# A change to a kernel

A Trainium2 kernel in Tile. Each change is traced through the code before it is run; then its result is given, and at the end why.

## The reference

~~~python
import numpy as np
import jax
import jax.numpy as jnp
def _softmax(x, axis=-1):
    return jax.nn.softmax(x, axis=axis)
def _gelu(x):
    return jax.nn.gelu(x, approximate=True)
def _silu(x):
    return jax.nn.silu(x)
def _sigmoid(x):
    return jax.nn.sigmoid(x)
def _layernorm(x, axis=-1, eps=1e-05):
    m = jnp.mean(x, axis=axis, keepdims=True)
    v = jnp.var(x, axis=axis, keepdims=True)
    return (x - m) / jnp.sqrt(v + eps)
def _scatter_add(tgt, idx, src, axis=0):
    return tgt.at[idx].add(src)
def _segment_sum(src, seg, n):
    return jax.ops.segment_sum(src, seg, n)
kernel_name = 'mk_flamingo_gated_d1_seqx_r4_e39b7e'
def setup_inputs(seed: int=0):
    np.random.seed(seed)
    _w = jnp.asarray
    def _rec_inputs():
        import jax
        import jax.numpy as jnp
        _rk = jax.random.key(seed)
        x = -0.000929 + 1 * jax.random.normal(jax.random.fold_in(_rk, 1), (8, 512, 256), jnp.float32)
        _lenS = 512 - jax.random.randint(jax.random.fold_in(_rk, 7), (8,), 0, max(1, 512 // 4) + 1, jnp.int32)
        _lenS2 = 1601 - jax.random.randint(jax.random.fold_in(_rk, 8), (8,), 0, max(1, 1601 // 4) + 1, jnp.int32)
        _ctx_1024P = jax.random.normal(jax.random.fold_in(_rk, 11), (8, 16, 256), jnp.float32)
        _ctx_1024c = jax.random.dirichlet(jax.random.fold_in(_rk, 511), 0.3 * jnp.ones((16,), jnp.float32), (8, 1601))
        _ctx_1024t = jnp.einsum('bsk,bkd->bsd', _ctx_1024c, _ctx_1024P)
        _ctx_1024t = _ctx_1024t * jax.lax.rsqrt(jnp.mean(jnp.square(_ctx_1024t)) + 1e-12) * 0.953939
        ctx_1024 = -1.52775e-05 + 0.999936 * (_ctx_1024t + 0.3 * jax.random.normal(jax.random.fold_in(_rk, 611), (8, 1601, 256), jnp.float32))
        _g = jax.random.normal(jax.random.fold_in(_rk, 9001), (2, 1), jnp.float32)
        _g = jnp.sign(_g) * jnp.maximum(jnp.abs(_g), 1.0) + (_g == 0) * 1.0
        g_xattn = _g[0]
        g_ffn = _g[1]
        return (x, ctx_1024, g_xattn, g_ffn)
    x, ctx_1024, g_xattn, g_ffn = _rec_inputs()
    def _L0_xattn_setup():
        import jax, jax.numpy as jnp
        import numpy as np
        B, N, L, D, H = (8, 128, 1024, 256, 16)
        key = jax.random.key(seed)
        ks = jax.random.split(key, 7)
        s = 1.0 / np.sqrt(D)
        return {'q': jax.random.normal(ks[0], (B, N, D), dtype=jnp.float32), 'k': jax.random.normal(ks[1], (B, L, D), dtype=jnp.float32), 'v': jax.random.normal(ks[2], (B, L, D), dtype=jnp.float32), 'Wq': jax.random.normal(ks[3], (D, D), dtype=jnp.float32) * s, 'Wk': jax.random.normal(ks[4], (D, D), dtype=jnp.float32) * s, 'Wv': jax.random.normal(ks[5], (D, D), dtype=jnp.float32) * s, 'Wo': jax.random.normal(ks[6], (D, D), dtype=jnp.float32) * s}
    _L0_xattn_all = _L0_xattn_setup()
    _L0_xattn_in = {k: v for k, v in _L0_xattn_all.items() if k in ('Wq', 'Wk', 'Wv', 'Wo')}
    del _L0_xattn_all
    def _L0_ffn_setup():
        import jax, jax.numpy as jnp
        import numpy as np
        N_EXPERTS = 8
        TOP_K = 2
        key = jax.random.key(seed)
        k1, k2, k3, k4 = jax.random.split(key, 4)
        B, T, C, H, E = (2, 512, 256, 1024, N_EXPERTS)
        x = jax.random.normal(k1, (B, T, C), dtype=jnp.float32)
        router_w = jax.random.normal(k2, (E, C), dtype=jnp.float32) * 0.02
        w1 = jax.random.normal(k3, (E, C, H), dtype=jnp.float32) * (1.0 / np.sqrt(C))
        w2 = jax.random.normal(k4, (E, H, C), dtype=jnp.float32) * (1.0 / np.sqrt(H))
        return {'x': x, 'router_w': router_w, 'w1': w1, 'w2': w2}
    _L0_ffn_all = _L0_ffn_setup()
    _L0_ffn_in = {k: v for k, v in _L0_ffn_all.items() if k in ('router_w', 'w1', 'w2')}
    del _L0_ffn_all
    return {'x': x, 'ctx_1024': ctx_1024, 'g_xattn': g_xattn, 'g_ffn': g_ffn, 'L0_xattn_Wq': _L0_xattn_in['Wq'], 'L0_xattn_Wk': _L0_xattn_in['Wk'], 'L0_xattn_Wv': _L0_xattn_in['Wv'], 'L0_xattn_Wo': _L0_xattn_in['Wo'], 'L0_ffn_router_w': _L0_ffn_in['router_w'], 'L0_ffn_w1': _L0_ffn_in['w1'], 'L0_ffn_w2': _L0_ffn_in['w2']}
def reference(x, ctx_1024, g_xattn, g_ffn, L0_xattn_Wq, L0_xattn_Wk, L0_xattn_Wv, L0_xattn_Wo, L0_ffn_router_w, L0_ffn_w1, L0_ffn_w2):
    import jax
    import jax.numpy as jnp
    def _L0_xattn_ref(q, k, v, Wq, Wk, Wv, Wo):
        import jax, jax.numpy as jnp
        import numpy as np
        B, N, L, D, H = (8, 128, 1024, 256, 16)
        Bq, Nq, Dm = q.shape
        Lk = k.shape[1]
        Hh = H
        Dh = Dm // Hh
        scale = Dm ** (-0.5)
        qh = (q @ Wq.T).reshape(Bq, Nq, Hh, Dh).transpose(0, 2, 1, 3)
        kh = (k @ Wk.T).reshape(Bq, Lk, Hh, Dh).transpose(0, 2, 1, 3)
        vh = (v @ Wv.T).reshape(Bq, Lk, Hh, Dh).transpose(0, 2, 1, 3)
        attn = jnp.einsum('bhnc,bhlc->bhnl', qh * scale, kh)
        attn = jax.nn.softmax(attn, axis=2)
        attn = attn / jnp.sum(attn, axis=-1, keepdims=True)
        out = jnp.einsum('bhnl,bhlc->bhnc', attn, vh)
        out = out.transpose(0, 2, 1, 3).reshape(Bq, Nq, Dm)
        return out @ Wo.T
    def _L0_ffn_ref(x, router_w, w1, w2):
        import jax, jax.numpy as jnp
        import numpy as np
        N_EXPERTS = 8
        TOP_K = 2
        B, T, C = x.shape
        E = N_EXPERTS
        xf = x.reshape(-1, C)
        logits = jnp.einsum('nc,ec->ne', xf, router_w)
        probs = jax.nn.softmax(logits, axis=-1)
        top_w, top_i = jax.lax.top_k(probs, TOP_K)
        top_w = top_w / jnp.sum(top_w, axis=-1, keepdims=True)
        comb = jnp.einsum('nk,nke->ne', top_w, jax.nn.one_hot(top_i, E, dtype=xf.dtype))
        h = jax.nn.gelu(jnp.einsum('nc,ech->enh', xf, w1), approximate=False)
        y = jnp.einsum('enh,ehc->enc', h, w2)
        out = jnp.einsum('ne,enc->nc', comb, y)
        return out.reshape(B, T, C)
    x = x + jnp.tanh(g_xattn[0]) * _L0_xattn_ref(_layernorm(x, axis=-1), ctx_1024, ctx_1024, L0_xattn_Wq, L0_xattn_Wk, L0_xattn_Wv, L0_xattn_Wo)
    x = x + jnp.tanh(g_ffn[0]) * _L0_ffn_ref(_layernorm(x, axis=-1), L0_ffn_router_w, L0_ffn_w1, L0_ffn_w2)
    return x
_drawn_inputs = setup_inputs
def setup_inputs(seed=0):
    import zlib
    import numpy as np
    out = dict(_drawn_inputs(seed))
    spreads = {}
    factors = {}
    for name, (base, spread) in spreads.items():
        noise = np.random.default_rng([zlib.crc32(name.encode()), seed]).standard_normal(out[name].shape)
        drawn = base * np.exp(spread * noise) if base else spread * noise
        out[name] = jnp.asarray(drawn.astype(out[name].dtype))
    for name, factor in factors.items():
        out[name] = (out[name] * factor).astype(out[name].dtype)
    return out
~~~

## The kernel

This version passes the check below.

~~~python
from contextlib import ExitStack
import concourse.bass as bass
import concourse.tile as tile
from concourse import mybir
from concourse._compat import with_exitstack
F32 = mybir.dt.float32
F32R = mybir.dt.float32r
I32 = mybir.dt.int32
U32 = mybir.dt.uint32
AF = mybir.ActivationFunctionType
ALU = mybir.AluOpType
AX = mybir.AxisListType
PS = bass.MemoryType.PSUM
DR = bass.MemoryType.DRAM
N, D, L, H, DH = 512, 256, 1601, 16, 16
E, HID = 8, 1024
NLT = 13
LP = 1602
CH = [(0, 384), (384, 384), (768, 384), (1152, 450)]
AHEAD = 3
BLK = 256
EPS = 1e-5
class Ordered:
    def __init__(self, tc, eng):
        self._tc, self._eng, self._last = tc, eng, None
    def pin(self):
        new, kind = [], self._eng.engine
        for i in reversed(self._tc.nc.cur_bb.bb.instructions):
            if i.engine == kind:
                if i.name == self._last:
                    break
                new.append(i)
            if len(new) > 24:
                break
        dep = mybir.DependencyInfo(mybir.DependencyClass.NoSync, mybir.DependencyReason.DATA)
        for i in reversed(new):
            if self._last is not None:
                self._tc.add_manual_dep(i, self._last, dep, reason="program order")
            self._last = i.name
    def __getattr__(self, name):
        f = getattr(self._eng, name)
        def g(*a, **k):
            r = f(*a, **k)
            self.pin()
            return r
        return g
@with_exitstack
def gated_xattn_moe(ctx: ExitStack, tc, x, ctxT, g1, g2, wqT, wkT, wvT, woT, rwT, w1, w2, cmat, crow, out):
    nc = tc.nc
    pe, ve, ac, po, sp = (Ordered(tc, e) for e in (nc.tensor, nc.vector, nc.scalar, nc.gpsimd, nc.sync))
    B = x.shape[0]
    T = B * N
    CAP = T
    NROW = E * CAP + BLK
    NBLK = (2 * T + E * (BLK - 1)) // BLK
    xnt = nc.dram_tensor("xn_table", (T + 128, D), F32).ap()
    lst = nc.dram_tensor("slot_list", (NROW, 2), I32).ap()
    const = ctx.enter_context(tc.tile_pool(name="const", bufs=1))
    actx = ExitStack()
    w = actx.enter_context(tc.tile_pool(name="w", bufs=1))
    dpool = actx.enter_context(tc.tile_pool(name="dscr", bufs=2, space=DR))
    cpool = actx.enter_context(tc.tile_pool(name="ctx", bufs=2))
    kstp = actx.enter_context(tc.tile_pool(name="kst", bufs=2))
    ktp = actx.enter_context(tc.tile_pool(name="kt", bufs=4))
    xp = actx.enter_context(tc.tile_pool(name="xp", bufs=1))
    sm = actx.enter_context(tc.tile_pool(name="sm", bufs=4))
    ep = actx.enter_context(tc.tile_pool(name="ep", bufs=3))
    sps = actx.enter_context(tc.tile_pool(name="sps", bufs=3, space=PS))
    avp = actx.enter_context(tc.tile_pool(name="avp", bufs=1, space=PS))
    mps = actx.enter_context(tc.tile_pool(name="mps", bufs=1, space=PS))
    XT, CT = {}, {}
    def load_x(b):
        xt = xp.tile([128, 4, D], F32, name=f"x{b}", tag="x")
        sp.dma_start(out=xt, in_=x[b].rearrange("(t p) d -> p t d", p=128))
        XT[b] = xt
    def load_ct(b, c):
        o, n = CH[c]
        ct = cpool.tile([128, 2, 450], F32, name=f"ct{b}_{c}", tag="ct")
        sp.dma_start(out=ct[:, :, 0:n], in_=ctxT[b].rearrange("(k p) l -> p k l", p=128)[:, :, o:o + n])
        CT[b, c] = ct
    ws = {}
    def load_w(nm, src, tmp=None):
        t = xp.tile([128, 2, D], F32, name="w" + nm, tag=tmp) if tmp else w.tile([128, 2, D], F32, name="w" + nm)
        sp.dma_start(out=t, in_=src.rearrange("(k p) f -> p k f", p=128))
        ws[nm] = t
    load_ct(0, 0)
    load_w("k", wkT, "an")
    load_w("v", wvT, "xnT2")
    load_ct(0, 1)
    load_x(0)
    ident = const.tile([128, 128], F32, name="ident")
    sp.dma_start(out=ident, in_=cmat[0])
    load_w("q", wqT)
    upper = const.tile([128, 128], F32, name="upper")
    sp.dma_start(out=upper, in_=cmat[1])
    rows = const.tile([128, 3, 64], F32, name="rows")
    sp.dma_start(out=rows, in_=crow)
    tg = const.tile([128, 2], F32, name="tg")
    sp.dma_start(out=tg[:, 0:1], in_=g1.rearrange("(a b) -> a b", a=1).to_broadcast([128, 1]))
    sp.dma_start(out=tg[:, 1:2], in_=g2.rearrange("(a b) -> a b", a=1).to_broadcast([128, 1]))
    load_w("o", woT)
    rw = w.tile([128, 2, E], F32, name="rw")
    sp.dma_start(out=rw, in_=rwT.rearrange("(k p) e -> p k e", p=128))
    iota8 = rows[:, 0, 0:E]
    ebase = rows[:, 1, 0:E]
    iotab = rows[:, 2, 0:NBLK]
    pidf = rows[:, 0, 63:64]
    mhalf = const.tile([128, 4], F32, name="mhalf")
    po.memset(mhalf, -0.5)
    ones = const.tile([128, 128], F32, name="ones")
    cum = const.tile([128, E], F32, name="cum")
    NV = 3
    qzs, vxs, vps = [], [], []
    for i in range(4):
        t = w.tile([128, 4, N], F32R, name=f"qz{i}")
        qzs.append(t)
    for i in range(2):
        t = w.tile([128, NLT, H, DH + 1], F32, name=f"vx{i}")
        vxs.append(t)
    for i in range(NV):
        t = w.tile([128, 4, 32], F32, name=f"vp{i}")
        vps.append(t)
    def zero_q(i):
        ve.memset(qzs[i].rearrange("p a n -> p (a n)").bitcast(F32), 0.0)
    def setup_rest():
        blank = xp.tile([128, 4, D], F32, name="blank", tag="an")
        z = blank[:, 3, :]
        po.memset(z, 0.0)
        li = blank.rearrange("p a d -> p (a d)")[:, 0:NROW // 64].bitcast(I32).rearrange("p (a c) -> p a c", c=2)
        ve.memset(li.rearrange("p a c -> p (a c)"), 0)
        ve.tensor_scalar(li[:, :, 0], li[:, :, 0], pidf, float(T), ALU.add, ALU.add)
        sp.dma_start(out=lst.rearrange("(a p) c -> p a c", p=128), in_=li)
        sp.dma_start(out=xnt[T:T + 128, :], in_=z)
        sp.dma_start(out=out[T:T + 128, :], in_=z)
    def misc(name):
        t = mps.tile([128, 512], F32, name=name, tag="misc")
        return t
    def ln_stats(src, nm):
        st = sm.tile([128, 4, 6], F32, name="st" + nm, tag="st", bufs=2)
        mv = sm.tile([128, 4, 2], F32, name="mv" + nm, tag="mv", bufs=2)
        for t in range(4):
            ve.bn_stats(st[:, t, :], src[:, t, :])
            if t:
                ve.bn_aggr(mv[:, t - 1, :], st[:, t - 1, :])
            yield "ev", 0.4
        ve.bn_aggr(mv[:, 3, :], st[:, 3, :])
        return mv
    def ln_apply(mv, src, dst, nm, gap=1):
        rs = sm.tile([128, 4], F32, name="rs" + nm, tag="rs", bufs=2)
        ng = sm.tile([128, 4], F32, name="nm" + nm, tag="nmn", bufs=2)
        po.tensor_scalar(rs, mv[:, :, 1], EPS, None, ALU.add)
        po.tensor_scalar(ng, mv[:, :, 0], -1.0, None, ALU.mult)
        yield "wait", gap
        po.tensor_tensor(rs, rs, mhalf, ALU.pow)
        for t in range(4):
            yield "wait", gap
            po.tensor_scalar(dst[:, t, :], src[:, t, :], ng[:, t:t + 1], rs[:, t:t + 1], ALU.add, ALU.mult)
        yield "wait", gap
    def transposed(src, dst, nm):
        for k in range(2):
            yield "pe", 0.5
            ps = misc(f"{nm}_{k}")
            for t in range(4):
                pe.transpose(ps[:, 128 * t:128 * t + 128], src[:, t, 128 * k:128 * k + 128], ident)
            yield "ev", 0.6
            ve.tensor_copy(dst[:, k, :], ps)
    class Lane:
        def __init__(self):
            self.q, self.req, self.ready, self.at = [], None, 0, -1
    posts, preps, back = Lane(), Lane(), Lane()
    lock = [None]
    def advance(lane):
        while lane.q:
            try:
                lane.req = next(lane.q[0])
                return
            except StopIteration:
                lane.q.pop(0)
                lane.req = None
    def add(lane, g):
        lane.q.append(g)
        if lane.req is None:
            advance(lane)
    evac_at = [-1]
    dve = [0.0]
    def fill(slot, pe_left, ev_rate):
        dve[0] = min(dve[0] + ev_rate, 0.6)
        moved = True
        while moved:
            moved = False
            for lane in ([lock[0], back] if lock[0] else [posts, preps, back]):
                if lane.req is None or lane.ready > slot:
                    continue
                kind, c = lane.req
                if kind == "wait":
                    lane.ready = slot + c
                    advance(lane)
                    moved = True
                    break
                if kind == "until":
                    if not c():
                        continue
                    advance(lane)
                    moved = True
                    break
                if kind == "pe" and pe_left >= c and evac_at[0] < slot:
                    pe_left -= c
                    advance(lane)
                    lane.at = slot
                    lock[0] = lane
                    moved = True
                    break
                if kind in ("ev", "ea") and (kind == "ea" or dve[0] > 0) and lane.at < slot:
                    if kind == "ev":
                        dve[0] -= c
                    advance(lane)
                    if lock[0] is lane:
                        lock[0] = None
                        evac_at[0] = slot
                    moved = True
                    break
    open_splits = [0]
    def split_store(src, dst, n, dram):
        po.tensor_scalar(dst[:, 0, 0:n], src[:, 0:n], 1.0, 0.0, ALU.mult, ALU.add)
        yield "wait", 1
        po.tensor_tensor(dst[:, 1, 0:n], src[:, 0:n], dst[:, 0, 0:n].bitcast(F32), ALU.subtract)
        open_splits[0] -= 1
        yield "wait", 2
        sp.dma_start(out=dram, in_=dst[:, :, 0:n].bitcast(F32))
    def stage(b, nm, ps, n, scale, dram):
        if b == 0:
            qs = kstp.tile([128, 2, N], F32R, name="s" + nm, tag="kst")
            if scale == 1.0:
                ac.copy(qs[:, 0, 0:n], ps[:, 0:n])
                ve.tensor_tensor(qs[:, 1, 0:n], ps[:, 0:n], qs[:, 0, 0:n].bitcast(F32), ALU.subtract)
            else:
                ac.activation(qs[:, 0, 0:n], ps[:, 0:n], AF.Copy, scale=scale)
                ve.scalar_tensor_tensor(qs[:, 1, 0:n], ps[:, 0:n], scale, qs[:, 0, 0:n].bitcast(F32), ALU.mult, ALU.subtract)
            sp.dma_start(out=dram, in_=qs[:, :, 0:n].bitcast(F32))
        else:
            qr = kstp.tile([128, N], F32, name="r" + nm, tag="kraw")
            ac.activation(qr[:, 0:n], ps[:, 0:n], AF.Copy, scale=scale)
            qs = kstp.tile([128, 2, N], F32R, name="s" + nm, tag="kst")
            open_splits[0] += 1
            add(back, split_store(qr, qs, n, dram))
    def split_ct(b, c, gap):
        n = CH[c][1]
        ct = CT.pop((b, c))
        cs = cpool.tile([128, 2, 2, 450], F32R, name=f"cs{b}_{c}", tag="cs")
        if not gap:
            ac.copy(cs[:, 0, :, 0:n], ct[:, :, 0:n])
            ve.tensor_tensor(cs[:, 1, :, 0:n], ct[:, :, 0:n], cs[:, 0, :, 0:n].bitcast(F32), ALU.subtract)
        else:
            for k in range(2):
                yield "wait", gap
                po.tensor_scalar(cs[:, 0, k, 0:n], ct[:, k, 0:n], 1.0, 0.0, ALU.mult, ALU.add)
                yield "wait", gap
                po.tensor_tensor(cs[:, 1, k, 0:n], ct[:, k, 0:n], cs[:, 0, k, 0:n].bitcast(F32), ALU.subtract)
        yield "wait", gap
        CS[b, c] = cs
    CS = {}
    KD, QD = {}, {}
    def prep_q(b):
        xt = XT[b]
        yield "ev", 0.4
        mv = yield from ln_stats(xt, f"a{b}")
        yield from ln_apply(mv, xt, xt, f"a{b}", 1 if b else 0)
        xnT = xp.tile([128, 2, N], F32, name=f"xnT{b}", tag="xnT")
        yield from transposed(xt, xnT, f"tp{b}")
        qd = dpool.tile([2, D, N], F32, name=f"qd{b}", tag="qd")
        for m in range(2):
            yield "pe", 0.9
            ps = misc(f"qp{b}_{m}")
            for k in range(2):
                if k:
                    yield "pe", 0.9
                pe.matmul(ps, ws["q"][:, k, 128 * m:128 * m + 128], xnT[:, k, :], start=k == 0, stop=k == 1)
            yield "until", lambda: open_splits[0] < 2
            yield "ea", 0.5
            stage(b, f"q{b}_{m}", ps, N, -1.0 / 16.0, qd[:, 128 * m:128 * m + 128, :].rearrange("a p n -> p a n"))
        QD[b] = qd
    TERMS = ((0, 0), (0, 1), (1, 0))
    def prep_kv(b):
        kds = []
        for m in range(2):
            kd = dpool.tile([2, 128, L], F32, name=f"kd{b}_{m}", tag=f"kd{m}")
            kds.append(kd)
        vx = vxs[b % 2]
        for c, (o, n) in enumerate(CH):
            if b == 0:
                if c + 1 < len(CH) and (b, c + 1) not in CT:
                    load_ct(b, c + 1)
                drain(split_ct(b, c, 0))
            yield "until", lambda: (b, c) in CS
            cs = CS.pop((b, c))
            if b > 0 and c + 1 < len(CH):
                if c + 2 < len(CH):
                    load_ct(b, c + 2)
                add(back, split_ct(b, c + 1, 1))
            for m in range(2):
                yield "pe", 0.95
                ps = misc(f"kp{b}_{c}_{m}")
                i = 0
                for k in range(2):
                    for a, d in TERMS:
                        pe.matmul(ps[:, 0:n], ws["ks"][:, a, k, 128 * m:128 * m + 128], cs[:, d, k, 0:n], start=i == 0, stop=i == 5)
                        i += 1
                yield "until", lambda: open_splits[0] < 2
                yield "ea", 0.4
                w_ = min(n, L - o)
                stage(b, f"k{b}_{c}_{m}", ps, w_, 1.0, kds[m][:, :, o:o + w_].rearrange("a p l -> p a l"))
            lts = list(range(o // 128, (o + n - 2) // 128 + 1))
            for g in range(0, len(lts), 2):
                sub = lts[g:g + 2]
                ps = None
                for u, lt in enumerate(sub):
                    lo, r = 128 * lt - o, min(128, L - 128 * lt)
                    yield "pe", 0.7
                    if ps is None:
                        ps = misc(f"vq{b}_{lt}")
                    i = 0
                    for k in range(2):
                        for a, d in TERMS:
                            pe.matmul(ps[0:r, 256 * u:256 * u + 256], cs[:, d, k, lo:lo + r], ws["vs"][:, a, k, :], start=i == 0, stop=i == 5)
                            i += 1
                rs = [min(128, L - 128 * lt) for lt in sub]
                if len(set(rs)) == 1:
                    groups = [(0, sub[0], len(sub), rs[0])]
                else:
                    groups = [(u, lt, 1, rs[u]) for u, lt in enumerate(sub)]
                yield "ev", 0.6
                for u, lt, q, r in groups:
                    ve.tensor_copy(vx[0:r, lt:lt + q, :, 0:DH], ps[0:r, 256 * u:256 * (u + q)].rearrange("p (s h d) -> p s h d", s=q, d=DH))
        KD[b, 0], KD[b, 1] = kds
    def prep(b):
        if (b, 0) not in CT:
            load_x(b)
            load_ct(b, 0)
            load_ct(b, 1)
            yield "wait", 12
        add(back, split_ct(b, 0, 1))
        yield from prep_q(b)
        if b + 1 < B:
            load_x(b + 1)
        yield from prep_kv(b)
        if b + 1 < B:
            load_ct(b + 1, 0)
            load_ct(b + 1, 1)
    KT = {}
    def load_heads(b, hg):
        kt = ktp.tile([128, 2, L], F32R, name=f"kt{b}_{hg}", tag="kt")
        qz = qzs[hg]
        kd, qd = KD[b, hg // 2], QD[b]
        f0 = 64 * (hg % 2)
        for par in range(2):
            for r in range(4):
                p0 = 64 * par + 16 * r
                s = kd[r // 2, f0:f0 + 64, :].rearrange("(p a d) l -> a d p l", p=2, a=2)[par]
                sp.dma_start(out=kt[p0:p0 + 16, :, :].bitcast(F32), in_=s)
                s = qd[r % 2, 64 * hg:64 * hg + 64, :].rearrange("(p a d) n -> a d p n", p=2, a=2)[par]
                sp.dma_start(out=qz[p0:p0 + 16].rearrange("q (p a) n -> q a p n", a=2)[:, par].bitcast(F32), in_=s)
        KT[b, hg] = kt
    AN = {}
    open_av = [0]
    scattered = [False]
    def save_av(b, hg, a):
        avs = sm.tile([128, N], F32, name=f"avs{b}_{hg}", tag="avs", bufs=1)
        ac.copy(avs, a)
        open_av[0] += 1
        return post_hg(b, hg, avs)
    def post_hg(b, hg, avs):
        yield "wait", 1
        if hg == 0:
            an = xp.tile([128, 4, D], F32, name=f"an{b}", tag="an")
            AN[b] = an
        yield "pe", 0.5
        ps = misc(f"avt{b}_{hg}")
        for t in range(4):
            pe.transpose(ps[:, 128 * t:128 * t + 128], avs[:, 128 * t:128 * t + 128], ident)
        open_av[0] -= 1
        v = ps.rearrange("p (t j c) -> p t j c", t=4, j=4)
        yield "ev", 0.6
        rd = sm.tile([128, 4, 4], F32, name=f"rd{b}_{hg}", tag="rd", bufs=2)
        ve.reciprocal(rd, v[:, :, :, DH])
        ve.tensor_tensor(AN[b][:, :, 64 * hg:64 * hg + 64].rearrange("p t (j d) -> p t j d", d=DH), v[:, :, :, 0:DH],
                         rd.unsqueeze(3).to_broadcast([128, 4, 4, DH]), ALU.mult)
        if hg == 3:
            yield "wait", 1
            yield from post(b)
    def post(b):
        an = AN[b]
        x1 = xp.tile([128, 4, D], F32, name=f"x1{b}", tag="x1")
        sp.dma_start(out=x1, in_=x[b].rearrange("(t p) d -> p t d", p=128))
        anT = xp.tile([128, 2, N], F32, name=f"anT{b}", tag="xnT2")
        yield from transposed(an, anT, f"at{b}")
        yield "wait", 1
        for g in range(2):
            ps = None
            for i in range(2):
                t = 2 * g + i
                yield "pe", 0.9
                if ps is None:
                    ps = misc(f"op{b}_{g}")
                for k in range(2):
                    pe.matmul(ps[:, 256 * i:256 * i + 256], anT[:, k, 128 * t:128 * t + 128], ws["o"][:, k, :], start=k == 0, stop=k == 1)
            yield "ev", 0.6
            ve.scalar_tensor_tensor(x1[:, 2 * g:2 * g + 2, :].rearrange("p a d -> p (a d)"), ps, tg[:, 0:1],
                                    x1[:, 2 * g:2 * g + 2, :].rearrange("p a d -> p (a d)"), ALU.mult, ALU.add)
        yield "ev", 0.4
        mv = yield from ln_stats(x1, f"f{b}")
        sp.dma_start(out=out[N * b:N * b + N, :].rearrange("(t p) d -> p t d", p=128), in_=x1)
        xn = xp.tile([128, 4, D], F32, name=f"xm{b}", tag="an")
        yield from ln_apply(mv, x1, xn, f"f{b}")
        sp.dma_start(out=xnt[N * b:N * b + N, :].rearrange("(t p) d -> p t d", p=128), in_=xn)
        xnT = xp.tile([128, 2, N], F32, name=f"xmT{b}", tag="xnT2")
        yield from transposed(xn, xnT, f"xt{b}")
        yield "wait", 1
        yield "pe", 0.9
        ps = misc(f"lg{b}")
        for t in range(4):
            for k in range(2):
                pe.matmul(ps[:, E * t:E * t + E], xnT[:, k, 128 * t:128 * t + 128], rw[:, k, :], start=k == 0, stop=k == 1)
        yield "ev", 0.1
        lg = sm.tile([128, 4, E], F32, name=f"lgs{b}", tag="lg", bufs=1)
        ve.tensor_copy(lg.rearrange("p t e -> p (t e)"), ps[:, 0:4 * E])
        yield "ev", 0.6
        mx = sm.tile([128, 4, 8], F32, name=f"mx{b}", tag="mx", bufs=1)
        ix = sm.tile([128, 4, 8], U32, name=f"ix{b}", tag="ix", bufs=1)
        for t in range(4):
            ve.max(mx[:, t, :], lg[:, t, :])
            ve.max_index(ix[:, t, :], mx[:, t, :], lg[:, t, :])
        ee = sm.tile([128, 4], F32, name=f"ee{b}", tag="ee", bufs=2)
        po.tensor_tensor(ee, mx[:, :, 1], mx[:, :, 0], ALU.subtract)
        yield "ev", 0.4
        ixf = sm.tile([128, 2, 4], F32, name=f"ixf{b}", tag="ixf", bufs=2)
        ve.tensor_copy(ixf, ix[:, :, 0:2].rearrange("p t k -> p k t"))
        oh = sm.tile([128, 2, 4, E], F32, name=f"oh{b}", tag="oh", bufs=1)
        for k in range(2):
            ve.tensor_tensor(oh[:, k], iota8.unsqueeze(1).to_broadcast([128, 4, E]),
                             ixf[:, k, :].unsqueeze(2).to_broadcast([128, 4, E]), ALU.is_equal)
        ac.activation(ee, ee, AF.Exp)
        wt = sm.tile([128, 2, 4], F32, name=f"wt{b}", tag="wt", bufs=2)
        po.tensor_scalar(wt[:, 0, :], ee, 1.0, None, ALU.add)
        ms = sm.tile([128, 4, E], F32, name=f"ms{b}", tag="ms", bufs=1)
        po.tensor_tensor(ms, oh[:, 0], oh[:, 1], ALU.add)
        cs = sm.tile([128, 4, E], F32, name=f"cs{b}", tag="cs", bufs=1)
        for t in range(4):
            po.tensor_copy(cs[:, t, :], cum)
            po.tensor_tensor(cum, cum, ms[:, t, :], ALU.add)
        yield "wait", 2
        yield "pe", 0.9
        ps = misc(f"rk{b}")
        for t in range(4):
            pe.matmul(ps[:, E * t:E * t + E], upper, ms[:, t, :], start=True, stop=False)
            pe.matmul(ps[:, E * t:E * t + E], ones, cs[:, t, :], start=False, stop=True)
        yield "ev", 0.3
        rk = sm.tile([128, 4, E], F32, name=f"rks{b}", tag="rk", bufs=1)
        ve.tensor_tensor(rk, ps[:, 0:4 * E].rearrange("p (t e) -> p t e", e=E), ebase.unsqueeze(1).to_broadcast([128, 4, E]), ALU.add)
        ve.reciprocal(wt[:, 0, :], wt[:, 0, :])
        for k in range(2):
            po.tensor_tensor(oh[:, k], oh[:, k], rk, ALU.mult)
        yield "wait", 1
        yield "ev", 0.3
        df = sm.tile([128, 2, 4], F32, name=f"df{b}", tag="df", bufs=2)
        ve.tensor_reduce(df, oh, AX.X, ALU.add)
        di = sm.tile([128, 8], I32, name=f"di{b}", tag="di", bufs=2)
        ve.tensor_copy(di, df.rearrange("p k t -> p (k t)"))
        po.tensor_tensor(wt[:, 1, :], ee, wt[:, 0, :], ALU.mult)
        en = sm.tile([128, 8, 2], I32, name=f"en{b}", tag="en", bufs=2)
        po.tensor_scalar(en[:, :, 1].bitcast(F32), wt.rearrange("p k t -> p (k t)"), tg[:, 1:2], None, ALU.mult)
        for t in range(4):
            po.tensor_scalar(en[:, t::4, 0], pidf.to_broadcast([128, 2]), float(N * b + 128 * t), None, ALU.add)
        for i in range(8):
            yield "wait", 2
            sc = po.indirect_dma_start(out=lst, out_offset=bass.IndirectOffsetOnAxis(di[:, i:i + 1], 0),
                                       in_=en[:, i, :], in_offset=None, bounds_check=NROW - 1, oob_is_err=False)
            if scattered[0]:
                tc.declare_no_dep(sc.ins, group="slots", reason="every row of the list is written by one scatter")
            tc.add_to_no_dep_group("slots", sc.ins)
            scattered[0] = True
    def drain(g):
        for _ in g:
            pass
    for nm in ("k", "v"):
        t = w.tile([128, 2, 2, D], F32R, name=f"w{nm}s")
        ac.copy(t[:, 0], ws[nm])
        ve.tensor_tensor(t[:, 1], ws[nm], t[:, 0].bitcast(F32), ALU.subtract)
        ws[nm + "s"] = t
    for t in vps:
        po.memset(t.rearrange("p a n -> p (a n)"), 0.0)
    for t in vxs:
        po.memset(t[:, :, :, DH], 1.0)
    po.memset(cum, 0.0)
    po.memset(ones, 1.0)
    ac.activation(tg, tg, AF.Tanh)
    zero_q(0)
    drain(prep_q(0))
    zero_q(1)
    drain(prep_kv(0))
    load_heads(0, 0)
    load_heads(0, 1)
    zero_q(2)
    zero_q(3)
    load_heads(0, 2)
    load_heads(0, 3)
    setup_rest()
    its = [(b, hg, lt) for b in range(B) for hg in range(4) for lt in range(NLT)]
    NP = 2 * len(its)
    S, ET, RC, NM = {}, {}, {}, {}
    av = [None]
    todo = [(b, hg) for b in range(1, B) for hg in range(4)]
    s_done = set()
    def rows_of(lt):
        return min(128, L - 128 * lt)
    def emit_s(p):
        if p >= NP:
            return
        b, hg, lt = its[p // 2]
        pr = p % 2
        r = rows_of(lt)
        s = sps.tile([128, 2, N], F32, name=f"s{p}", tag="s")
        S[p] = s
        for h in range(2):
            pe.matmul(s[0:r, h, :], KT[b, hg][:, pr, 128 * lt:128 * lt + r], qzs[hg][:, 2 * pr + h, :], start=True, stop=True)
        if lt == NLT - 1 and pr == 1:
            s_done.add((b, hg))
    def emit_max(p):
        if p >= NP:
            return
        r = rows_of(its[p // 2][2])
        nm = sm.tile([128, 2], F32, name=f"nm{p}", tag="nm")
        ve.tensor_reduce(nm[0:r], S[p][0:r], AX.X, ALU.min)
        NM[p] = nm
    def emit_av(it):
        b, hg, lt = its[it]
        r = rows_of(lt)
        if lt == 0:
            a = avp.tile([128, N], F32, name=f"av{it}", tag="av")
            av[0] = a
        e = ET.pop(it)
        for j in range(4):
            pe.matmul(av[0][32 * j:32 * j + 32, :], vps[it % NV][0:r, j, :], e[0:r, j, :], start=lt == 0, stop=lt == NLT - 1)
    for p in range(AHEAD):
        emit_s(p)
    emit_max(0)
    emit_max(1)
    ended = None
    for p in range(NP):
        if p % 104 == 104 - AHEAD - 8 and p + 104 < NP:
            q = p
            if preps.req: print("FORCE", p, posts.req, preps.req, len(preps.q))
            while preps.req or back.req:
                fill(q, 9.0, 9.0)
                q += 1
        it, pr = p // 2, p % 2
        b, hg, lt = its[it]
        r = rows_of(lt)
        emit_max(p + 2)
        if pr == 0:
            e = ep.tile([128, 4, N], F32, name=f"e{it}", tag="e")
            ET[it] = e
            rc = sm.tile([128, 4], F32, name=f"rc{it}", tag="rc")
            RC[it] = rc
        s, nm = S.pop(p), NM.pop(p)
        rc = RC[it]
        for h in range(2):
            j = 2 * pr + h
            ac.activation(ET[it][0:r, j, :], s[0:r, h, :], AF.Exp, bias=nm[0:r, h:h + 1], scale=-1.0, accum_out=rc[0:r, j:j + 1])
        if pr == 1:
            ve.reciprocal(rc[0:r], rc[0:r])
            po.tensor_tensor(vps[it % NV][0:r, :, 0:DH + 1], vxs[b % 2][0:r, lt, 4 * hg:4 * hg + 4, :],
                             rc[0:r].unsqueeze(2).to_broadcast([r, 4, DH + 1]), ALU.mult)
        if ended is not None:
            q = p
            while open_av[0]:
                fill(q, 9.0, 9.0)
                q += 1
            add(posts, save_av(*ended))
            ended = None
        emit_s(p + AHEAD)
        if pr == 0 and it > 0:
            emit_av(it - 1)
            if lt == 0:
                ended = (*its[it - 1][:2], av[0])
        if hg == 0 and lt == 1 and pr == 0 and b + 1 < B:
            add(preps, prep(b + 1))
        fill(p, 0.95 if pr == 1 else 0.0, 0.22)
        while todo:
            b2, h2 = todo[0]
            if (b2 > 0 and (b2 - 1, h2) not in s_done) or (b2, h2 // 2) not in KD or b2 not in QD:
                break
            todo.pop(0)
            print("load", p, b2, h2)
            load_heads(b2, h2)
    emit_av(len(its) - 1)
    add(posts, save_av(*its[-1][:2], av[0]))
    p = NP
    while posts.req or preps.req or back.req:
        fill(p, 9.0, 9.0)
        p += 1
    actx.close()
    fctx = ExitStack()
    fc = fctx.enter_context(tc.tile_pool(name="fc", bufs=1))
    wp = fctx.enter_context(tc.tile_pool(name="fw", bufs=2))
    fp = fctx.enter_context(tc.tile_pool(name="fp", bufs=2))
    tps = fctx.enter_context(tc.tile_pool(name="tps", bufs=2, space=PS))
    hps = fctx.enter_context(tc.tile_pool(name="hps", bufs=3, space=PS))
    yps = fctx.enter_context(tc.tile_pool(name="yps", bufs=2, space=PS))
    ps = tps.tile([128, 512], F32, name="cnt", tag="t")
    pe.matmul(ps[:, 0:E], ones, cum, start=True, stop=True)
    ci = fc.tile([128, E], I32, name="ci")
    ve.tensor_scalar(ci, ps[:, 0:E], float(BLK - 1), None, ALU.add)
    ve.tensor_scalar(ci, ci, 8, None, ALU.arith_shift_right)
    nb = fc.tile([128, E], F32, name="nb")
    ve.tensor_copy(nb, ci)
    cb = fc.tile([128, E], F32, name="cb")
    ve.tensor_copy(cb[:, 0:1], nb[:, 0:1])
    for e in range(1, E):
        ve.tensor_tensor(cb[:, e:e + 1], cb[:, e - 1:e], nb[:, e:e + 1], ALU.add)
    be = fc.tile([128, NBLK], F32, name="be")
    bs = fc.tile([128, NBLK], F32, name="bs")
    tmp = fc.tile([128, NBLK], F32, name="tmp")
    ve.memset(be, 0.0)
    ve.memset(bs, 0.0)
    for e in range(E):
        ve.tensor_scalar(tmp, iotab, cb[:, e:e + 1], None, ALU.is_ge)
        ve.tensor_tensor(be, be, tmp, ALU.add)
        ve.scalar_tensor_tensor(bs, tmp, nb[:, e:e + 1], bs, ALU.mult, ALU.add)
    ve.tensor_tensor(bs, iotab, bs, ALU.subtract)
    ve.tensor_scalar(bs, bs, float(BLK), None, ALU.mult)
    ve.scalar_tensor_tensor(bs, be, float(CAP), bs, ALU.mult, ALU.add)
    bi = fc.tile([128, 2, NBLK], I32, name="bi")
    ve.tensor_scalar(bi[:, 0, :], bs, float(E * CAP), None, ALU.min)
    ve.tensor_scalar(bi[:, 1, :], be, float(E - 1), None, ALU.min)
    IDS, XR, XS, WA, WB, WAS, WBS, HS = {}, {}, {}, {}, {}, {}, {}, {}
    def reg(j, i, top):
        v = nc.sync.value_load(bi[0:1, j, i:i + 1], min_val=0, max_val=top)
        sp.pin()
        return v
    def load_ids(i):
        if i < NBLK:
            t = fp.tile([128, 2, 2], I32, name=f"ids{i}", tag="ids", bufs=6)
            sp.dma_start(out=t, in_=lst[bass.DynSlice(reg(0, i, E * CAP), BLK), :].rearrange("(s p) c -> p s c", p=128))
            IDS[i] = t
    def load_wa(i):
        if i < NBLK:
            t = wp.tile([128, 2, HID], F32, name=f"wa{i}", tag="wa")
            sp.dma_start(out=t, in_=w1[bass.DynSlice(reg(1, i, E - 1), 1), :, :].rearrange("o (k p) h -> p (o k) h", p=128))
            WA[i] = t
    def load_wb(i):
        if i < NBLK:
            t = wp.tile([128, 8, D], F32, name=f"wb{i}", tag="wb")
            sp.dma_start(out=t, in_=w2[bass.DynSlice(reg(1, i, E - 1), 1), :, :].rearrange("o (k p) h -> p (o k) h", p=128))
            WB[i] = t
    def gather(i):
        if i < NBLK:
            t = fp.tile([128, 2, D], F32, name=f"xr{i}", tag="xr", bufs=3)
            for s in range(2):
                po.indirect_dma_start(out=t[:, s, :], out_offset=None, in_=xnt, in_offset=bass.IndirectOffsetOnAxis(IDS[i][:, s, 0:1], 0),
                                      bounds_check=T + 127, oob_is_err=False)
            XR[i] = t
    def split_w(raw, out_, i, j, nm):
        if i >= NBLK:
            return
        if j == 0:
            t = wp.tile([128, 2, 2048], F32R, name=f"{nm}{i}", tag=nm)
            out_[i] = t
        src = raw[i].rearrange("p a b -> p (a b)")[:, 512 * j:512 * j + 512]
        dst = out_[i][:, :, 512 * j:512 * j + 512]
        ac.copy(dst[:, 0, :], src)
        ve.tensor_tensor(dst[:, 1, :], src, dst[:, 0, :].bitcast(F32), ALU.subtract)
        if j == 3:
            del raw[i]
    def xpose(i):
        if i >= NBLK:
            return
        xr = XR.pop(i)
        ps = tps.tile([128, 512], F32, name=f"xps{i}", tag="t")
        for k in range(2):
            for s in range(2):
                pe.transpose(ps[:, 256 * k + 128 * s:256 * k + 128 * s + 128], xr[:, s, 128 * k:128 * k + 128], ident)
        xs = fp.tile([128, 2, 2, BLK], F32R, name=f"xs{i}", tag="xs")
        ac.copy(xs[:, 0].rearrange("p k n -> p (k n)"), ps)
        ve.tensor_tensor(xs[:, 1].rearrange("p k n -> p (k n)"), ps, xs[:, 0].rearrange("p k n -> p (k n)").bitcast(F32), ALU.subtract)
        XS[i] = xs
    def gemm1(i, g):
        if i >= NBLK:
            return
        if g == 0:
            t = fp.tile([128, 2, 8, BLK], F32R, name=f"hs{i}", tag="hs")
            HS[i] = t
        xs, wa, hs = XS[i], WAS[i].rearrange("p a (k h) -> p a k h", k=2), HS[i]
        ps = hps.tile([128, 2, BLK], F32, name=f"hp{i}_{g}", tag="h")
        for u in range(2):
            m = 2 * g + u
            n = 0
            for k in range(2):
                for a, c in TERMS:
                    pe.matmul(ps[:, u, :], wa[:, a, k, 128 * m:128 * m + 128], xs[:, c, k, :], start=n == 0, stop=n == 5)
                    n += 1
        gl = fp.tile([128, 2, BLK], F32, name=f"gl{i}_{g}", tag="gl", bufs=3)
        ac.activation(gl, ps, AF.Gelu)
        ac.copy(hs[:, 0, 2 * g:2 * g + 2, :], gl)
        ve.tensor_tensor(hs[:, 1, 2 * g:2 * g + 2, :], gl, hs[:, 0, 2 * g:2 * g + 2, :].bitcast(F32), ALU.subtract)
        if g == 3:
            del XS[i], WAS[i]
    def gemm2(i, s):
        hs, wb = HS[i], WBS[i].rearrange("p a (k c) -> p a k c", k=8)
        ps = yps.tile([128, D], F32, name=f"yp{i}_{s}", tag="y")
        n = 0
        for k in range(8):
            for a, c in TERMS:
                pe.matmul(ps, hs[:, a, k, 128 * s:128 * s + 128], wb[:, c, k, :], start=n == 0, stop=n == 23)
                n += 1
        return ps
    def put(i, s, ps):
        ids = IDS[i]
        ys = fp.tile([128, D], F32, name=f"ys{i}_{s}", tag="ys", bufs=4)
        ve.tensor_scalar(ys, ps, ids[:, s, 1:2].bitcast(F32), None, ALU.mult)
        po.indirect_dma_start(out=out, out_offset=bass.IndirectOffsetOnAxis(ids[:, s, 0:1], 0), in_=ys, in_offset=None,
                              bounds_check=T + 127, oob_is_err=True, compute_op=ALU.add)
    for i in range(4):
        load_ids(i)
        if i < 3:
            load_wa(i) if i < 2 else None
        if i < 2:
            load_wb(i)
    for i in range(3):
        gather(i)
    for j in range(4):
        split_w(WA, WAS, 0, j, "was")
    load_wa(2)
    xpose(0)
    for g in range(4):
        gemm1(0, g)
        split_w(WA, WAS, 1, g, "was")
    xpose(1)
    for j in range(4):
        split_w(WB, WBS, 0, j, "wbs")
    for i in range(NBLK):
        load_ids(i + 4)
        load_wa(i + 3)
        load_wb(i + 2)
        gather(i + 3)
        for g in range(4):
            gemm1(i + 1, g)
            split_w(WA, WAS, i + 2, g, "was")
        xpose(i + 2)
        p0 = gemm2(i, 0)
        for j in range(3):
            split_w(WB, WBS, i + 1, j, "wbs")
        put(i, 0, p0)
        p1 = gemm2(i, 1)
        split_w(WB, WBS, i + 1, 3, "wbs")
        put(i, 1, p1)
        del HS[i], WBS[i]
    fctx.close()
_INS = ["x", "ctx_1024", "g_xattn", "g_ffn", "L0_xattn_Wq", "L0_xattn_Wk", "L0_xattn_Wv", "L0_xattn_Wo", "L0_ffn_router_w", "L0_ffn_w1", "L0_ffn_w2"]
def _layout(inputs):
    import numpy as np
    c = np.ascontiguousarray
    B = inputs["x"].shape[0]
    a = {
        "x": c(inputs["x"]),
        "ctxT": c(np.pad(np.transpose(inputs["ctx_1024"], (0, 2, 1)), ((0, 0), (0, 0), (0, LP - L)))),
        "g1": c(inputs["g_xattn"]),
        "g2": c(inputs["g_ffn"]),
        "wqT": c(np.transpose(inputs["L0_xattn_Wq"])),
        "wkT": c(np.transpose(inputs["L0_xattn_Wk"])),
        "wvT": c(np.transpose(inputs["L0_xattn_Wv"])),
        "woT": c(np.transpose(inputs["L0_xattn_Wo"])),
        "rwT": c(np.transpose(inputs["L0_ffn_router_w"])),
        "w1": c(inputs["L0_ffn_w1"]),
        "w2": c(inputs["L0_ffn_w2"]),
    }
    cm = np.zeros((2, 128, 128), np.float32)
    cm[0] = np.eye(128)
    cm[1] = np.triu(np.ones((128, 128)), 1)
    cr = np.zeros((128, 3, 64), np.float32)
    cr[:, 0, 0:E] = np.arange(E)
    cr[:, 0, 63] = np.arange(128)
    cr[:, 1, 0:E] = np.arange(E) * (B * N)
    cr[:, 2, :] = np.arange(64)
    a["cmat"], a["crow"] = cm, cr
    return a
def kernel(**inputs):
    import numpy as np
    import concourse.bacc as bacc
    from concourse.bass_utils import run_bass_kernel_spmd
    arrays = _layout({k: np.asarray(inputs[k]) for k in _INS})
    B = arrays["x"].shape[0]
    nc = bacc.Bacc("TRN2", target_bir_lowering=False, num_devices=1)
    args = [nc.dram_tensor(k, a.shape, mybir.dt.from_np(a.dtype), kind="ExternalInput").ap() for k, a in arrays.items()]
    o = nc.dram_tensor("out", (B * N + 128, D), F32, kind="ExternalOutput").ap()
    with tile.TileContext(nc) as tc:
        gated_xattn_moe(tc, *args, o)
    r = run_bass_kernel_spmd(nc, [arrays], core_ids=[0])
    return r.results[0]["out"][:B * N].reshape(B, N, D)
~~~

## The check

Each version is built for the chip and then run in the instruction-level simulator with its race detector on. The run must end, and the outputs must be finite and agree with the reference within bounds. A version can fail by a data race, a semaphore race, a deadlock, NaN or inf, wrong values, a read of memory that it has not written, or a refusal by the build. The simulator fills memory that was never written with NaN and refuses most reads of bytes that still belong to an earlier tile. Tile gives a tile its slot at its first write; tiles of one tag take their slots in the order in which the code first writes them, while other ready work may be reordered; a deadlock over slots is found when the kernel is built.

## Change 1, to the kernel above

~~~diff
--- before.py
+++ after.py
@@ -167,7 +167,7 @@
     class Lane:
         def __init__(self):
             self.q, self.req, self.ready, self.at = [], None, 0, -1
-    posts, preps, back = Lane(), Lane(), Lane()
+    posts, preps, quer, back = Lane(), Lane(), Lane(), Lane()
     lock = [None]
     def advance(lane):
         while lane.q:
@@ -188,7 +188,7 @@
         moved = True
         while moved:
             moved = False
-            for lane in ([lock[0], back] if lock[0] else [posts, preps, back]):
+            for lane in ([lock[0], back] if lock[0] else [posts, preps, quer, back]):
                 if lane.req is None or lane.ready > slot:
                     continue
                 kind, c = lane.req
@@ -333,19 +333,15 @@
                     ve.tensor_copy(vx[0:r, lt:lt + q, :, 0:DH], ps[0:r, 256 * u:256 * (u + q)].rearrange("p (s h d) -> p s h d", s=q, d=DH))
         KD[b, 0], KD[b, 1] = kds
     def prep(b):
-        if (b, 0) not in CT:
-            load_x(b)
-            load_ct(b, 0)
-            load_ct(b, 1)
-            yield "wait", 12
         add(back, split_ct(b, 0, 1))
-        yield from prep_q(b)
-        if b + 1 < B:
-            load_x(b + 1)
         yield from prep_kv(b)
         if b + 1 < B:
             load_ct(b + 1, 0)
             load_ct(b + 1, 1)
+    def prep_x(b):
+        yield from prep_q(b)
+        if b + 1 < B:
+            load_x(b + 1)
     KT = {}
     def load_heads(b, hg):
         kt = ktp.tile([128, 2, L], F32R, name=f"kt{b}_{hg}", tag="kt")
@@ -504,6 +500,10 @@
     load_heads(0, 2)
     load_heads(0, 3)
     setup_rest()
+    if B > 1:
+        load_ct(1, 0)
+        load_ct(1, 1)
+        load_x(1)
     its = [(b, hg, lt) for b in range(B) for hg in range(4) for lt in range(NLT)]
     NP = 2 * len(its)
     S, ET, RC, NM = {}, {}, {}, {}
@@ -548,8 +548,8 @@
     for p in range(NP):
         if p % 104 == 104 - AHEAD - 8 and p + 104 < NP:
             q = p
-            if preps.req: print("FORCE", p, posts.req, preps.req, len(preps.q))
-            while preps.req or back.req:
+            if preps.req or quer.req: print("FORCE", p, posts.req, preps.req, len(preps.q))
+            while preps.req or quer.req or back.req:
                 fill(q, 9.0, 9.0)
                 q += 1
         it, pr = p // 2, p % 2
@@ -584,7 +584,8 @@
                 ended = (*its[it - 1][:2], av[0])
         if hg == 0 and lt == 1 and pr == 0 and b + 1 < B:
             add(preps, prep(b + 1))
-        fill(p, 0.95 if pr == 1 else 0.0, 0.22)
+            add(quer, prep_x(b + 1))
+        fill(p, 0.95 if pr == 1 else 0.0, 0.30)
         while todo:
             b2, h2 = todo[0]
             if (b2 > 0 and (b2 - 1, h2) not in s_done) or (b2, h2 // 2) not in KD or b2 not in QD:
@@ -595,7 +596,7 @@
     emit_av(len(its) - 1)
     add(posts, save_av(*its[-1][:2], av[0]))
     p = NP
-    while posts.req or preps.req or back.req:
+    while posts.req or preps.req or quer.req or back.req:
         fill(p, 9.0, 9.0)
         p += 1
     actx.close()
~~~

### Trace

1. The diff, hunk by hunk.
   - Hunk 1 adds a lane, `quer`.
   - Hunk 2 puts it third in `fill`, after `preps` and before `back`.
   - Hunk 3 strips `prep` to `split_ct` plus `prep_kv`; `prep_q` and the next `load_x` move to `prep_x`. Tags x, xnT, qd, kraw, kst, misc, and st, mv, rs, nmn in `sm`.
   - Hunk 4 loads ct(1,0), ct(1,1) and x1 after `setup_rest`.
   - Hunk 5 adds `quer.req` to the forced drain.
   - Hunk 6 queues `prep_x` and raises the DVE rate to 0.30.
   - Hunk 7 adds `quer` to the final drain.

2. Hunks 1 and 2, `misc`: one PSUM slot, now shared by three lanes. Can `quer` take it between another lane's matmul and its evacuation? A "pe" step sets `lock[0] = lane`, and the list becomes `[lock[0], back]` until an "ev" or "ea" of that lane. `back` never allocates `misc`. In `prep_q` every pe run ends in one ev or ea. The slot is exclusive.

3. Hunk 3, staging. kraw and kst have two slots each. Both lanes pass `open_splits[0] < 2` before `stage`, and the count falls only once the second read of `src` is emitted. A holder of the lock waiting there still lets `back` run, so no Python loop spins for ever.

4. Hunk 4. ct has two slots; the batch 0 chunks were all read by drained splits. The x slot was last read by the `prep_q(0)` transposes, already emitted. `prep_kv(1)` loads chunk 2 after CS(1,0) exists, so the slot is released. For later b, `prep` loads ct(b+1,0..1) and `prep_x` loads x(b+1) at their ends. Every name is defined before use.

5. `load_heads` needs `s_done` of (b2-1,h2), `KD` and `QD`. Do these flags imply that the DRAM stores were emitted? `QD[b] = qd` follows the second `stage`. For b > 0 `stage` only does `add(back, split_store(...))`; the `sp.dma_start` comes after `yield "wait", 1` and `yield "wait", 2`. With `back` idle, `add` runs the first Pool op. In the same fill the first wait is passed, the subtraction is emitted and `ready = slot + 1`. The DMA is emitted one slot later. So at the end of that slot, QD is set and the m=1 store does not yet exist.

6. Did the old order cover this? There `prep_kv` ran after `prep_q` in one lane, so KD came many slots after QD, and the k store was followed by three or four v matmul steps. Now QD may be the last flag set. The question is which lane finishes last, and when.

7. Counting "pe" steps. `prep_kv` has 4 x 2 of 0.95 for k and 3+3+3+4 = 13 of 0.7 for v, 21 in all. `prep_q` has 2 + 4 = 6. `posts` has avt 1, at 2, op 4, xt 2, lg 1, rk 1 = 11 for the previous batch, and one more avt after each of slots 26, 52 and 78. Only odd slots give 0.95, and no two steps fit into one. `preps` stands before `quer` and always wants pe once CS is there, so `quer` gets mostly what is left and ends last.

8. Batch 0 (making b=1): no previous post. `split_ct(1,0)` sets CS about slot 6, `preps` begins at 7; 21 + 6 + 2 steps are 29 odd slots, ending near 64. `s_done` of (0,2) comes when `emit_s(77)` runs, at p = 74. The first query projections are stored by then. This batch is safe.

9. Batch 1 (making b=2): the old post adds 11. From slot 3 on, 11 + 21 + 6 + 2 steps, and the hg 2 avt around 79, need about 40 odd slots, ending near 82. Could waste push this past the forced drain at p%104 = 93, which empties `back` too? An ev needs `dve[0] > 0`; one debit is at most 0.6 and two slots return 0.6, so evacuation on the even slot is seldom held. `back` takes about 11 slots for a chunk's split and two stores, against ten or more of `preps`, so blocking is small. The finish lies about 82 to 88, after 74 and before 93.

10. At that slot the `while todo` loop runs straight after `fill`. KD is set; s_done has (1,0), (1,1), (1,2). It calls `load_heads(2,0)`, (2,1) and (2,2) together. For hg = 2 the source is `qd[r % 2, 64 * hg:64 * hg + 64, :]`, rows 128 to 191, which lie in the m=1 half whose store is still waiting in `back`. The heads 0 and 1 read rows 0 to 127, staged at least four slots earlier.

11. What does that read meet? qd is a tag of `dpool` with `bufs=2`. The m=0 store has been emitted, but rows 128 to 255 have had no write under the new tile. Tile orders accesses as the code emits them, so the read goes first and the later store waits for it. That is not a data race; the bytes are an earlier tile's.

12. Remaining places. vx[b % 2] is written only after the last use by batch b-2 was emitted, and the older kd tiles were read by earlier `load_heads` calls. The rate 0.30 changes only placement. No new operand kind appears, and the SBUF pools do not grow.

13. Forecast: the ordering fault in steps 5 to 10 is the only one found. It depends on the slot count of step 9, which puts the finish inside the window 74 to 92 for the batches that carry an old post. The first sign should be a read of the qd half that still belongs to an earlier tile; stale, finite scores would be the alternative.

Verdict before the run: it reads memory that it has not written, or goes out of bounds (chance of passing: 21 in 100).

### Result

The version produced NaN or inf.

~~~text
NonfiniteError: qd2_3266 has 16384 nan elements, 100%
~~~

## Trying a fix

Steps 5 and 10 found it: the message's qd2 is read before its m=1 store, and 16384 is one 16 x 2 x 512 source of `load_heads`, wholly unwritten. Publishing through `back` behind the stores orders every reader; KD, which has the same slip, gets it too.

~~~diff
--- before.py
+++ after.py
@@ -261,4 +261,7 @@
     CS = {}
     KD, QD = {}, {}
+    def publish(table, key, val):
+        table[key] = val
+        yield from ()
     def prep_q(b):
         xt = XT[b]
@@ -279,5 +282,5 @@
             yield "ea", 0.5
             stage(b, f"q{b}_{m}", ps, N, -1.0 / 16.0, qd[:, 128 * m:128 * m + 128, :].rearrange("a p n -> p a n"))
-        QD[b] = qd
+        add(back, publish(QD, b, qd))
     TERMS = ((0, 0), (0, 1), (1, 0))
     def prep_kv(b):
@@ -332,5 +335,6 @@
                 for u, lt, q, r in groups:
                     ve.tensor_copy(vx[0:r, lt:lt + q, :, 0:DH], ps[0:r, 256 * u:256 * (u + q)].rearrange("p (s h d) -> p s h d", s=q, d=DH))
-        KD[b, 0], KD[b, 1] = kds
+        for m in range(2):
+            add(back, publish(KD, (b, m), kds[m]))
     def prep(b):
         add(back, split_ct(b, 0, 1))
~~~

`back` is first in, first out, so each flag appears only after its stores are emitted. With `back` idle, as in batch 0, `add` runs `publish` at once, so the initial `load_heads` calls find both tables. The flags may come some slots later, but the forced drain at p%104 = 93 empties `back` before `emit_s` needs the next batch at 101. No pool grows. The remaining risk is a fault that the NaN stop hid. Chance of passing: 88 in 100.

The patched version passed the check.

The run confirms that the repaired order passes; it does not isolate the KD hunk, nor was the patched version run on a chip. "is read before its m=1 store" is more than the message shows: it names no rows, so that half is likely. The patch cures the fault and keeps the separate lane. Since `back` is one queue, a flag may also wait behind an unrelated chunk split.

## Why change 1 failed

A readiness flag may open a read only once the write that it stands for has been emitted, because Tile orders accesses as the code emits them. `QD[b]` stood for a store still queued on `back`.

The kernel before the change holds the same gate and the same deferred store, but there `prep_kv` followed `prep_q` in one lane, so KD came many slots after QD.

A chip would be harmed too: the read would take whatever those unwritten DRAM bytes held (not run).

The trace in hindsight. The forecast of a failure and of its fault was right; the recorded kind is NaN or inf, not the verdict's read of unwritten memory. Step 5 decided it, and steps 6 to 10 carried it to the load. The counts of 21, 6 and 11 steps, `emit_s(77)` at p = 74 and the forced drain at 93 hold. A failure in batch 2 and not in batch 1 fits steps 8 and 9.

Step 11 errs for the simulator in "the bytes are an earlier tile's": the whole read came back NaN, so no older values were read there. That also removes the "stale, finite scores" of step 13 for the simulator. The "first sign" of step 13 is wrong too: no read was refused as belonging to an earlier tile. The slot range of step 9 stays an estimate, and which half was read stays likely. The patched version passed, which bears out the order of flag and store as the fault.

To carry over. When a producer is split into separate lanes, check for every readiness flag that no read it opens can be emitted before the store, which may still be queued when the flag is set, because the work that used to follow in the same lane may have been hiding the gap.
